# A change to a kernel

A Trainium2 kernel in raw Bass. Each change is traced through the code before it is run; then its result is given, and at the end why.

## The inputs

From the reference program:

~~~python
kernel_name = 'mk_gnn_preln_d2_gnn_r8_460af6'
~~~

The reference program's inputs, by name, type and shape:

~~~text
x: float32 [1250, 512]
src: int32 [21250]
dst: int32 [21250]
node_vec1: float32 [1250, 1]
L0_gnn_f_w1: float32 [64, 16]
L0_gnn_f_b1: float32 [16]
L0_gnn_f_w2: float32 [16, 16]
L0_gnn_f_b2: float32 [16]
L0_gnn_s1_w: float32 [4, 16, 512]
L0_gnn_s1_b: float32 [4, 512]
L0_gnn_b1_w: float32 [4, 16, 512]
L0_gnn_b1_b: float32 [4, 512]
L0_gnn_wq: float32 [4, 512, 512]
L0_gnn_bq: float32 [4, 512]
L0_gnn_wk: float32 [4, 512, 512]
L0_gnn_bk: float32 [4, 512]
L0_gnn_wv: float32 [4, 512, 512]
L0_gnn_bv: float32 [4, 512]
L0_gnn_wo: float32 [4, 512, 512]
L0_gnn_bo: float32 [4, 512]
L0_gnn_s2_w: float32 [4, 16, 512]
L0_gnn_s2_b: float32 [4, 512]
L0_gnn_b2_w: float32 [4, 16, 512]
L0_gnn_b2_b: float32 [4, 512]
L0_gnn_m_w1: float32 [4, 512, 512]
L0_gnn_m_b1: float32 [4, 512]
L0_gnn_m_w2: float32 [4, 512, 512]
L0_gnn_m_b2: float32 [4, 512]
L1_gnn_W1: float32 [512, 512]
L1_gnn_b1: float32 [512]
L1_gnn_W2: float32 [512, 512]
L1_gnn_b2: float32 [512]
~~~

## The kernel

This version passes the check below. Parts that the changes do not touch are left out, as marked.

~~~python
from contextlib import ExitStack
import concourse.bass as bass
from concourse import mybir
ALU = mybir.AluOpType
ACT = mybir.ActivationFunctionType
F32 = mybir.dt.float32
F32R = mybir.dt.float32r
F16 = mybir.dt.float16
BF16 = mybir.dt.bfloat16
I32 = mybir.dt.int32
AX_X = mybir.AxisListType.X
N = 1250
D = 512
E = 21250
L = 4
H = 4
DH = D // H
C = 16
NFREQ = 32
T = 125
NT = N // T
W = 2 * T
NC = NT // 2
KD = D // 128
EC = E // T
QUAD = 4
ECP = EC + QUAD
KC = 96
UNITS = 2 * H
EPS = 1e-5
SCALE = DH ** -0.5
BIG = 1e38
FLOOR = 1e30
MAGIC = 1.5 * 2.0 ** 23
COLS = [(0, 512), (512, 1024), (1024, N)]
PIECES = [(0, 4), (4, 8), (8, NT)]
AHEAD = 1
AHEAD_OF = "sb y yT yTp zC v_e ct ct_t ct_e bst_out bmask bdone ttr Te zB k_e Tp cnt_out q_st qg wa vt".split()
LOW_ROWS = 112
def build(nc, x, src, dst, node_vec1, f_w1, f_b1, f_w2, f_b2, s1_w, s1_b, b1_w, b1_b, wq, bq, wk, bk, wv, bv,
          wo, bo, s2_w, s2_b, b2_w, b2_b, m_w1, m_b1, m_w2, m_b2, g_W1, g_b1, g_W2, g_b2, out):
    counts_dram = nc.dram_tensor("counts_scratch", [N, N], F32, kind="Internal").ap()
    q_dram = nc.dram_tensor("q_scratch", [NC, 128, KD * W], F32, kind="Internal").ap()
    bias_dram = nc.dram_tensor("edge_bias_scratch", [N, N], F32, kind="Internal").ap()
    with ExitStack() as ctx:
        at = [(nc.sbuf_base + 31) // 32 * 32]
        def place(name, shape, dt, where):
            return nc.alloc_sbuf_tensor_at(name, shape, dt, offset=where)
        def region(nbytes):
            start = at[0]
            at[0] += (nbytes + 31) // 32 * 32
            assert at[0] <= nc.sbuf_usable_end, at[0]
            return start
        def sb(name, shape, dt=F32):
            n = 1
            for k in shape[1:]:
                n *= k
            return place(name, shape, dt, region(n * (2 if dt in (F16, BF16) else 4)))
        def sem(name):
            return ctx.enter_context(nc.semaphore(name))
# ... lines 61 to 63 left out
        V = place("V", [T, 2, NT, D], F32R, r_kv + 2 * 4 * KD * N)
        pbuf = sb("pbuf", [T, 2 * N])
        P = pbuf[:, :].rearrange("p (b n) -> p b n", b=2)
# ... lines 67 to 69 left out
        PT = place("PT", [T, 2, 2, NT, W], F32R, r_pt)
        wa = place("wa", [128, 3, 2, KD, D], F32R, r_pt)
        WV, WK, WQ = (wa[:, i] for i in range(3))
# ... lines 73 to 76 left out
        WO = wm[:, 0]
        wa_raw = place("wa_raw", [128, 3, KD, D], F32, r_kv)
        wmS = place("wmS", [128, 2, 2, KD, D], F32R, r_kv + 4 * 3 * KD * D)
        hT = place("hT", [128, 2, KD, W], F32R, r_kv + 4 * 7 * KD * D)
# ... lines 81 to 88 left out
        yT = place("yT", [128, 2, KD, W], F32R, r_qg)
# ... lines 90 to 113 left out
        def packer(start, end):
            cur = [start]
            def pack(name, shape, dt=F32):
                here = cur[0]
                n = 1
                for k in shape[1:]:
                    n *= k
                cur[0] += (n * (2 if dt in (F16, BF16) else 4) + 31) // 32 * 32
                assert cur[0] <= end + 31, (name, cur[0] - start)
                return place(name, shape, dt, here)
            return pack
# ... lines 125 to 177 left out
        ps = ctx.enter_context(nc.psum_tensor("ps", [128, 8, 512], F32))
# ... lines 179 to 182 left out
        ps_yT = ps[:, 4:6, :]
        ps_q = ps[:, 6:8, :]
# ... lines 185 to 195 left out
        def rows(ap2):
            return ((0, LOW_ROWS), (LOW_ROWS, T))
        def settled(eng):
            eng.sem_inc(s["settled"], 1)
        @block.sync
        def _(sp):
# ... lines 202 to 215 left out
            def load_w(slot, w, name):
                sp.dma_start(slot, w.rearrange("(k p) n -> p k n", p=128)).then_inc(s[name], 16)
            def lay(w, l):
                return w[bass.ds(l, 1)].rearrange("a k n -> (a k) n") if not isinstance(l, int) else w[l]
            def row(b, l):
                return b[bass.ds(l, 1), :] if not isinstance(l, int) else b[l:l + 1, :]
            def load_attn(l, to):
                load_w(to[:, 0], lay(wv, l), "ldA")
                load_w(to[:, 1], lay(wk, l), "ldA")
                load_w(to[:, 2], lay(wq, l), "ldA")
                sp.dma_start(bvb[:, :], row(bv, l).to_broadcast([T, D])).then_inc(s["ldA"], 16)
            def load_ln(l, sw, sbias, bw, bbias):
                for q in (0, 32, 64):
                    sp.dma_start(lnw[q:q + C, 0, :], lay(sw, l)).then_inc(s["ldLN"], 16)
                    sp.dma_start(lnw[q + C:q + C + 1, 0, :], row(sbias, l)).then_inc(s["ldLN"], 16)
                    sp.dma_start(lnw[q:q + C, 1, :], lay(bw, l)).then_inc(s["ldLN"], 16)
                    sp.dma_start(lnw[q + C:q + C + 1, 1, :], row(bbias, l)).then_inc(s["ldLN"], 16)
            def load_o(l):
                load_w(WO, lay(wo, l), "ldO")
                sp.dma_start(bob[:, :], row(bo, l).to_broadcast([T, D])).then_inc(s["ldO"], 16)
            def load_m(l):
                load_w(wm[:, 1], lay(m_w1, l), "ldM")
                load_w(wm[:, 2], lay(m_w2, l), "ldM")
                sp.dma_start(b2b[:, :], row(m_b2, l).to_broadcast([T, D])).then_inc(s["ldM"], 16)
            def load_bias(g, u):
                for a, b in ((0, LOW_ROWS), (LOW_ROWS, T)):
                    start = g * W + u * T + a
                    view = bias_dram[bass.ds(start, b - a), :] if not isinstance(g, int) else bias_dram[start:start + b - a, :]
                    sp.dma_start(bt[a:b, u, :], view).then_inc(s[f"st{u}"], 16)
            def q_view(c):
                return q_dram[c] if isinstance(c, int) else q_dram[bass.ds(c, 1)].rearrange("a p n -> (a p) n")
# ... lines 247 to 259 left out
            def load_x(c):
                for u in range(2):
                    sp.dma_start(xs[:, u, :], x[(2 * c + u) * T:(2 * c + u + 1) * T, :]).then_inc(s["g_x"], 16)
            def layer(l, last):
                with sp.Fori(0, NC) as c:
                    sp.wait_ge(s["q_e"], KD * (l * NC + c + 1))
                    sp.dma_start(q_view(c), qc_flat).then_inc(s["q_st"], 16)
                sp.wait_ge(s["q_mm"], KD * NC * (l + 1))
                settled(sp)
                for u in range(2):
                    load_bias(0, u)
                sp.wait_ge(s["q_st"], AHEAD + 16 * NC * (l + 1))
                settled(sp)
                sp.dma_start(qc_flat, q_view(0)).then_inc(s["q_ld"], 16)
                sp.wait_ge(s["lnS"], 2 * l + 1)
                settled(sp)
                load_ln(l, s2_w, s2_b, b2_w, b2_b)
                with sp.Fori(0, NC - 1) as g:
                    G = l * NC + g
                    sp.wait_ge(s["qg"], AHEAD + H * (G + 1))
                    sp.dma_start(qc_flat, q_view(g + 1)).then_inc(s["q_ld"], 16)
                    for u in range(2):
                        sp.wait_ge(s["ttr"], AHEAD + (UNITS * G + UNITS - 1 + u))
                        load_bias(g + 1, u)
                sp.wait_ge(s["lnS"], 2 * l + 2)
                settled(sp)
                if not last:
                    load_ln(l + 1, s1_w, s1_b, b1_w, b1_b)
                sp.wait_ge(s["PV"], H * NC * (l + 1))
                settled(sp)
                if not last:
                    load_attn(l + 1, wa_raw)
                else:
                    load_w(wa_raw[:, 0], g_W1, "ldA")
                    sp.dma_start(bvb[:, :], g_b2.rearrange("(a n) -> a n", a=1).to_broadcast([T, D])).then_inc(s["ldA"], 16)
                    load_x(0)
                sp.wait_ge(s["zB"], AHEAD + (2 * NC * (l + 1)))
                settled(sp)
                if not last:
                    load_o(l + 1)
                sp.wait_ge(s["zC"], AHEAD + (2 * NC * (l + 1)))
                if not last:
                    load_m(l + 1)
                else:
                    sp.wait_ge(s["wa"], AHEAD + 3 * L + 1)
                    load_w(W2[:, :, :], g_W2, "ldG")
# ... lines 306 to 319 left out
        def _(pool):
# ... lines 321 to 355 left out
            def split_wa(raw, l, i, loads=64):
                n = 3 * l + i
                pool.wait_ge(s["ldA"], 64 * l + loads)
                settled(pool)
                g.tensor_copy(wa[:, i, 0], raw[:, i]).then_inc(s["wa_hi"], 1)
                pool.wait_ge(s["wa_hi"], n + 1)
                settled(pool)
                g.tensor_tensor(wa[:, i, 1], raw[:, i], wa[:, i, 0].bitcast(F32), ALU.subtract).then_inc(s["wa"], 1)
# ... lines 364 to 367 left out
            def split_ln(i):
                pool.wait_ge(s["ldLN"], 192 * (i + 1))
                pool.wait_ge(s["sb"], AHEAD + NC * i)
                settled(pool)
                g.tensor_copy(lnS[:, :, :], lnw[:, :, :]).then_inc(s["lnhi"], 1)
                pool.wait_ge(s["lnhi"], i + 1)
                settled(pool)
                q = slice(32, 32 + C + 1)
                g.tensor_tensor(lnS[q, :, :], lnw[q, :, :], lnS[q, :, :].bitcast(F32), ALU.subtract).then_inc(s["lnS"], 1)
                pool.wait_ge(s["lnS"], i + 1)
                settled(pool)
            def cond_chunk(f, c):
                pool.wait_ge(s["sb"], AHEAD + f)
                settled(pool)
                g.tensor_copy(condc[:, :], condS[:, bass.ds(c * W, W)].bitcast(F32)).then_inc(s["condc"], 1)
# ... lines 383 to 385 left out
            with pool.Fori(0, NT) as t:
# ... lines 387 to 396 left out
                g.tensor_tensor(blk_bias[:, :, :], blk_mask[:, :, :], blk_ln[:, :, :], ALU.add).then_inc(s["bdone"], 1)
            def q_head(G, h):
                pool.wait_ge(s["q_ld"], 16 * (G + 1))
                settled(pool)
                g.tensor_copy(qg[:, 0, h, :], qc[:, h, :]).then_inc(s["qgh"], 1)
                pool.wait_ge(s["qgh"], H * G + h + 1)
                settled(pool)
                g.tensor_tensor(qg[:, 1, h, :], qc[:, h, :], qg[:, 0, h, :].bitcast(F32), ALU.subtract).then_inc(s["qg"], 1)
            def v_split(l, c):
                for u in range(2):
                    i = 2 * (l * NC + c) + u
                    pool.wait_ge(s["vt"], AHEAD + i + 1)
                    settled(pool)
                    vh = V[:, 0, bass.ds(2 * c + u, 1), :].rearrange("p a d -> p (a d)")
                    vl = V[:, 1, bass.ds(2 * c + u, 1), :].rearrange("p a d -> p (a d)")
                    g.tensor_copy(vh, ztmp[:, u, :]).then_inc(s["vhi"], 1)
                    pool.wait_ge(s["vhi"], i + 1)
                    g.tensor_tensor(vl, ztmp[:, u, :], vh.bitcast(F32), ALU.subtract).then_inc(s["v_e"], 1)
            def layer(l, last):
                with pool.Fori(0, NC - 1) as c:
                    cond_chunk(2 * NC * l + c + 1, c + 1)
                    v_split(l, c)
                v_split(l, NC - 1)
                pool.wait_ge(s["v_mm"], NC * (l + 1))
                settled(pool)
                for h in range(H):
                    q_head(l * NC, h)
                with pool.Fori(0, NC - 1) as g_:
                    G = l * NC + g_
                    for h in range(H):
                        pool.wait_ge(s["S"], UNITS * G + 2 * h + 2)
                        q_head(G + 1, h)
                split_ln(2 * l + 1)
                for c in range(NC):
                    cond_chunk(2 * NC * l + NC + c, c)
                    if c >= 2 and not (last and c > 2):
                        split_wa(wa_raw, l + 1, c - 2, 32 if last else 64)
                if not last:
                    split_ln(2 * l + 2)
                    cond_chunk(2 * NC * (l + 1), 0)
# ... lines 437 to 443 left out
        def _(act):
# ... lines 445 to 457 left out
            act.wait_ge(s["i_st"], 3)
            sc.activation(dis0[:, :], dis_a[:, :], ACT.Exp, scale=-0.5).then_inc(s["i_st"], 1)
            act.wait_ge(s["i_st"], 9)
            for t in range(NT):
                sc.activation(z[:, t, :], z[:, t, :], ACT.Relu, bias=dis_b[:, t:t + 1], scale=dis[:, t:t + 1]).then_inc(s["z0"], 1)
            with act.Fori(0, NT) as t:
                act.wait_ge(s["ct_mm"], t + 1)
                act.wait_ge(s["ct_t"], AHEAD + 3 * t)
                sc.activation(ct, ps_S, ACT.Copy, accum_out=deg[:, bass.ds(t, 1)]).then_inc(s["ct"], 1)
                act.wait_ge(s["cnt_out"], AHEAD + 16 * t)
                act.wait_ge(s["bmask"], AHEAD + t)
                for p, (a, b) in enumerate(PIECES):
                    act.wait_ge(s["ct_t"], AHEAD + (t * 3 + p + 1))
                    sc.activation(cblk[:, a:b, :], ps_T[0:T, p, 0:(b - a) * T].rearrange("p (t n) -> p t n", n=T),
                                  ACT.Copy).then_inc(s["ct_e"], 1)
                act.wait_ge(s["bmax"], t + 1)
                sc.activation(blk_ln[:, :, :], blk_max[:, :, :], ACT.Ln).then_inc(s["bln"], 1)
            def rsqrt0(f):
                act.wait_ge(s["stats"], f + 1)
                sc.activation(lnv[:, :], mv[:, :, 1], ACT.Ln, bias=eps[:, :]).then_inc(s["lnv"], 1)
                act.wait_ge(s["lnv"], f + 1)
                sc.activation(r0[:, :], lnv[:, :], ACT.Exp, scale=-0.5).then_inc(s["r0"], 1)
            def yT_out(f):
                act.wait_ge(s["yTp"], AHEAD + f + 1)
                sc.activation(yT[:, 0].rearrange("p (a k) n -> p a (k n)", a=2), ps_yT[:, :, 0:2 * W], ACT.Copy).then_inc(s["yThi"], 1)
            def q_out(l, c):
                act.wait_ge(s["q_st"], AHEAD + 16 * (l * NC + c))
                act.wait_ge(s["qg"], AHEAD + H * NC * l)
                for j in range(KD):
                    act.wait_ge(s["q_mm"], KD * (l * NC + c) + (j | 1) + 1)
                    sc.activation(qc[:, j, :], ps_q[:, j // 2, (j % 2) * W:(j % 2 + 1) * W], ACT.Identity,
                                  bias=cols[:, bass.ds(l * KD + j, 1)], scale=SCALE).then_inc(s["q_e"], 1)
            def k_out(l, c):
                for j in range(KD):
                    act.wait_ge(s["k_mm"], KD * (l * NC + c) + (j | 1) + 1)
                    sc.activation(kT[:, 0, j, bass.ds(c * W, W)], ps_yT[:, j // 2, (j % 2) * W:(j % 2 + 1) * W], ACT.Identity,
                                  bias=cols[:, bass.ds(l * KD + (L * KD + j), 1)]).then_inc(s["khi"], 1)
            def h_out(l, c):
                for j in range(KD):
                    act.wait_ge(s["h_mm"], KD * (l * NC + c) + (j | 1) + 1)
                    for o, name in ((hT[:, 0, j, :], "hhi"), (qc[:, j, :], "hraw")):
                        sc.activation(o, ps_q[:, j // 2, (j % 2) * W:(j % 2 + 1) * W], ACT.Relu,
                                      bias=cols[:, bass.ds(2 * L * KD + l * KD + j, 1)]).then_inc(s[name], 1)
            def split_m(l):
                act.wait_ge(s["ldM"], 48 * (l + 1))
                act.wait_ge(s["PV"], H * NC * (l + 1))
                for i in range(2):
                    sc.activation(wmS[:, i, 0], wm[:, 1 + i], ACT.Copy).then_inc(s["wm_hi"], 1)
            def exp_unit(U, u):
                act.wait_ge(s["ttr"], AHEAD + U + 1)
                if u is not None:
                    sc.activation(P[:, u, :], P[:, u, :], ACT.Exp, bias=nmx[:, u:u + 1], scale=-1.0,
                                  accum_out=den[:, u:u + 1]).then_inc(s["exp"], 1)
            def turn_out(U, h, u):
                for i, (a, b) in enumerate(PIECES):
                    act.wait_ge(s["Tp"], AHEAD + 3 * U + i + 1)
                    sc.activation(PT[:, h % 2, 0, a:b, u * T:(u + 1) * T],
                                  ps_T[0:T, i, 0:(b - a) * T].rearrange("p (t n) -> p t n", n=T), ACT.Copy).then_inc(s["Thi"], 1)
            def attn_out(G, h):
                act.wait_ge(s["PV"], H * G + h + 1)
                sc.activation(outTg[:, h, :], ps_q[:, h % 2, 0:W], ACT.Copy).then_inc(s["oT"], 1)
            def attn_group(G, last):
                for k in range(UNITS):
                    h, u = k // 2, k % 2
                    turn_out(UNITS * G + k, h, u)
                    if k + 2 < UNITS or not last:
                        exp_unit(UNITS * G + k + 2, u)
                    if u == 1 and h >= 1:
                        attn_out(G, h - 1)
                attn_out(G, H - 1)
            def layer(l):
                f = 2 * NC * l
                with act.Fori(0, NC - 1) as c:
                    yT_out(f + c)
                    rsqrt0(f + c + 1)
                    q_out(l, c)
                    k_out(l, c)
                yT_out(f + NC - 1)
                q_out(l, NC - 1)
                k_out(l, NC - 1)
                exp_unit(UNITS * NC * l, 0)
                exp_unit(UNITS * NC * l + 1, 1)
                with act.Fori(0, NC - 1) as g_:
                    attn_group(l * NC + g_, False)
                attn_group(l * NC + NC - 1, True)
                f2 = 2 * NC * l + NC
                rsqrt0(f2)
                split_m(l)
                with act.Fori(0, NC) as c:
                    yT_out(f2 + c)
                    rsqrt0(f2 + c + 1)
                    h_out(l, c)
            rsqrt0(0)
            with act.Fori(0, L) as l:
                layer(l)
            fg = 2 * NC * L
            act.wait_ge(s["g_dg"], 1)
            sc.activation(dis_a[:, :], dis_b[:, :], ACT.Ln).then_inc(s["g_dg"], 1)
            act.wait_ge(s["g_dg"], 2)
            sc.activation(dis0[:, :], dis_a[:, :], ACT.Exp, scale=-0.5).then_inc(s["g_dg"], 1)
            for c in range(NC):
                yT_out(fg + c)
                if c + 1 < NC:
                    rsqrt0(fg + c + 1)
            for j in range(KD):
                act.wait_ge(s["g_agd"], j + 1)
                sc.activation(aggT[:, j, :], aggT[:, j, :], ACT.Relu,
                              bias=cols[:, 3 * L * KD + j:3 * L * KD + j + 1]).then_inc(s["g_agT"], 1)
        @block.vector
        def _(dve):
# ... lines 568 to 574 left out
            v.tensor_copy(iota16[:, :], iota_i[:, :])
            v.tensor_scalar(freq[:, :], freq_i[:, :], 1.0 / 16, None, ALU.mult).then_inc(s["prefix"], 1)
            dve.wait_ge(s["prefix"], 2)
            dve.wait_ge(s["small_ld"], 16 * 5)
# ... lines 579 to 614 left out
            def tab_step(ins):
                n_tab[0] += 1
                ins.then_inc(s["tab"], 1)
                dve.wait_ge(s["tab"], n_tab[0])
            R = [rtab[:, i * NT:(i + 1) * NT] for i in range(6)]
# ... lines 620 to 671 left out
            def front_stats(f, c):
                for u in range(2):
                    e = v.bn_stats(stats[:, u, :], tile_of(c, u))
                e.then_inc(s["bn"], 1)
                dve.wait_ge(s["bn"], f + 1)
                settled(dve)
                for u in range(2):
                    e = v.bn_aggr(mv[:, u, :], stats[:, u, :])
                e.then_inc(s["stats"], 1)
            def tile_of(c, u):
                i = 2 * c + u
                return z[:, i, :] if isinstance(i, int) else z[:, bass.ds(i, 1), :].rearrange("p a d -> p (a d)")
            def front_norm(f, c):
                dve.wait_ge(s["r0"], f + 1)
                dve.wait_ge(s["stats"], f + 1)
                v.scalar_tensor_tensor(out=nt_a[:, :], in0=mv[:, :, 1], scalar=EPS, in1=r0[:, :], op0=ALU.add,
                                       op1=ALU.mult).then_inc(s["nw"], 1)
                dve.wait_ge(s["nw"], 4 * f + 1)
                v.tensor_tensor(nt_b[:, :], nt_a[:, :], r0[:, :], ALU.mult).then_inc(s["nw"], 1)
                dve.wait_ge(s["nw"], 4 * f + 2)
                v.tensor_scalar(nt_c[:, :], nt_b[:, :], -0.5, 1.5, ALU.mult, ALU.add).then_inc(s["nw"], 1)
                dve.wait_ge(s["nw"], 4 * f + 3)
                v.tensor_tensor(rstd[:, :], nt_c[:, :], r0[:, :], ALU.mult).then_inc(s["nw"], 1)
                dve.wait_ge(s["nw"], 4 * f + 4)
                for u in range(2):
                    e = v.tensor_scalar(xn[:, u, :], tile_of(c, u), mv[:, u, 0:1], rstd[:, u:u + 1], ALU.subtract, ALU.mult)
                e.then_inc(s["xn"], 1)
            def front_mod(f):
                dve.wait_ge(s["sb"], AHEAD + f + 1)
                dve.wait_ge(s["xn"], f + 1)
                dve.wait_ge(s["yTp"], AHEAD + f)
                for u in range(2):
                    e = v.scalar_tensor_tensor(out=y[:, u, :], in0=ps_sb[:, u, 0, :], scalar=1.0, in1=xn[:, u, :],
                                               op0=ALU.add, op1=ALU.mult)
                e.then_inc(s["ysc"], 1)
                dve.wait_ge(s["ysc"], f + 1)
                for u in range(2):
                    e = v.tensor_tensor(y[:, u, :], y[:, u, :], ps_sb[:, u, 1, :], ALU.add)
                e.then_inc(s["y"], 1)
            def yT_low(f):
                dve.wait_ge(s["yThi"], f + 1)
                v.tensor_tensor(yT[:, 1].rearrange("p (a k) n -> p a (k n)", a=2), ps_yT[:, :, 0:2 * W],
                                yT[:, 0].bitcast(F32).rearrange("p (a k) n -> p a (k n)", a=2), ALU.subtract).then_inc(s["yT"], 1)
            def h_low(l, c):
                for j in range(KD):
                    dve.wait_ge(s["hraw"], KD * (l * NC + c) + j + 1)
                    v.tensor_tensor(hT[:, 1, j, :], qc[:, j, :], hT[:, 0, j, :].bitcast(F32), ALU.subtract).then_inc(s["h_e"], 1)
            def split_m(l, i):
                dve.wait_ge(s["wm_hi"], 2 * l + i + 1)
                v.tensor_tensor(wmS[:, i, 1], wm[:, 1 + i], wmS[:, i, 0].bitcast(F32), ALU.subtract).then_inc(s["wmS"], 1)
            def k_out(l, c):
                for j in range(KD):
                    dve.wait_ge(s["khi"], KD * (l * NC + c) + (j | 1) + 1)
                    v.scalar_tensor_tensor(out=kT[:, 1, j, bass.ds(c * W, W)], in0=ps_yT[:, j // 2, (j % 2) * W:(j % 2 + 1) * W],
                                           scalar=cols[:, bass.ds(l * KD + (L * KD + j), 1)],
                                           in1=kT[:, 0, j, bass.ds(c * W, W)].bitcast(F32), op0=ALU.add,
                                           op1=ALU.subtract).then_inc(s["k_e"], 1)
            def v_out(l, c):
                dve.wait_ge(s["ldA"], 64 * (l + 1))
                dve.wait_ge(s["v_mm"], l * NC + c + 1)
                dve.wait_ge(s["v_e"], AHEAD + 2 * (l * NC + c))
                for u in range(2):
                    v.tensor_tensor(ztmp[:, u, :], ps_q[0:T, u, :], bvb[:, :], ALU.add).then_inc(s["vt"], 1)
            def score_max(G, U, u, first):
                dve.wait_ge(s["S"], U + 1)
                dve.wait_ge(s[f"st{u}"], 32 * (G + 1))
                if not first:
                    dve.wait_ge(s["Tp"], AHEAD + (3 * (U - 1)))
                settled(dve)
                v.tensor_tensor_reduce(out=P[:, u, :], in0=ps_S, in1=bt[:, u, :], scale=-1.0, scalar=FLOOR,
                                       op0=ALU.add, op1=ALU.min, accum_out=nmx[:, u:u + 1]).then_inc(s["ttr"], 1)
            def normalise(U, u):
                dve.wait_ge(s["exp"], U + 1)
                v.tensor_scalar(dmx[:, u:u + 1], den[:, u:u + 1], 1e-30, None, ALU.max).then_inc(s["dmx"], 1)
                dve.wait_ge(s["dmx"], U + 1)
                v.reciprocal(rden[:, u:u + 1], dmx[:, u:u + 1]).then_inc(s["rden"], 1)
                dve.wait_ge(s["rden"], U + 1)
                v.tensor_scalar(P[:, u, :], P[:, u, :], rden[:, u:u + 1], None, ALU.mult).then_inc(s["P"], 1)
            def turn_low(U, h, u):
                for i, (a, b) in enumerate(PIECES):
                    dve.wait_ge(s["Thi"], 3 * U + i + 1)
                    o = PT[:, h % 2, :, a:b, u * T:(u + 1) * T]
                    v.tensor_tensor(o[:, 1], ps_T[0:T, i, 0:(b - a) * T].rearrange("p (t n) -> p t n", n=T),
                                    o[:, 0].bitcast(F32), ALU.subtract).then_inc(s["Te"], 1)
            def attn_add(l, g_):
                dve.wait_ge(s["ldO"], 32 * (l + 1))
                G = l * NC + g_
                for u in range(2):
                    dve.wait_ge(s["wo_mm"], 2 * G + u + 1)
                    v.tensor_tensor(ztmp[:, u, :], ps_q[0:T, u, :], bob[:, :], ALU.add).then_inc(s["zt"], 1)
                for u in range(2):
                    dve.wait_ge(s["zt"], 2 * G + u + 1)
                    v.tensor_tensor(tile_of(g_, u), tile_of(g_, u), ztmp[:, u, :], ALU.add).then_inc(s["zB"], 1)
            def mlp_add(l, c):
                dve.wait_ge(s["ldM"], 48 * (l + 1))
                a = l * NC + c
                for u in range(2):
                    dve.wait_ge(s["o_mm"], 2 * a + u + 1)
                    v.tensor_tensor(ztmp[:, u, :], ps_q[0:T, u, :], b2b[:, :], ALU.add).then_inc(s["zct"], 1)
                for u in range(2):
                    dve.wait_ge(s["zct"], 2 * a + u + 1)
                    v.tensor_tensor(tile_of(c, u), tile_of(c, u), ztmp[:, u, :], ALU.add).then_inc(s["zC"], 1)
            def attn_chunk(l, g_, last):
                G = l * NC + g_
                for k in range(UNITS):
                    n = k + 2
                    if n < UNITS or not last:
                        score_max(G + n // UNITS, UNITS * G + n, n % 2, False)
                    turn_low(UNITS * G + k, k // 2, k % 2)
                    if n < UNITS or not last:
                        normalise(UNITS * G + n, n % 2)
                attn_add(l, g_)
            def front_relu(c):
                f = 2 * NC * L + c
                dve.wait_ge(s["g_x"], 32 * (c + 1))
                v.tensor_tensor(z[:, 2 * c:2 * c + 2, :], z[:, 2 * c:2 * c + 2, :], xs[:, :, :], ALU.add).then_inc(s["g_xz"], 1)
                dve.wait_ge(s["g_xz"], c + 1)
                front_stats(f, c)
                front_norm(f, c)
                dve.wait_ge(s["xn"], f + 1)
                dve.wait_ge(s["yTp"], AHEAD + f)
                v.tensor_scalar(y, xn, 0.0, None, ALU.max).then_inc(s["y"], 1)
            def layer(l, last):
                f = 2 * NC * l
                dve.wait_ge(s["zC"], AHEAD + f)
                settled(dve)
                with dve.Fori(0, NC - 1) as c:
                    yT_low(f + c)
                    front_stats(f + c + 1, c + 1)
                    front_norm(f + c + 1, c + 1)
                    k_out(l, c)
                    front_mod(f + c + 1)
                    v_out(l, c)
                yT_low(f + NC - 1)
                k_out(l, NC - 1)
                v_out(l, NC - 1)
                for u in range(2):
                    score_max(l * NC, UNITS * NC * l + u, u, True)
                    normalise(UNITS * NC * l + u, u)
                with dve.Fori(0, NC - 1) as g_:
                    attn_chunk(l, g_, False)
                attn_chunk(l, NC - 1, True)
                dve.wait_ge(s["zB"], AHEAD + f + 2 * NC)
                dve.wait_ge(s["Tp"], AHEAD + 3 * UNITS * NC * (l + 1))
                f2 = 2 * NC * l + NC
                front_stats(f2, 0)
                front_norm(f2, 0)
                front_mod(f2)
                split_m(l, 0)
                split_m(l, 1)
                with dve.Fori(0, NC - 1) as c:
                    yT_low(f2 + c)
                    front_stats(f2 + c + 1, c + 1)
                    front_norm(f2 + c + 1, c + 1)
                    h_low(l, c)
                    front_mod(f2 + c + 1)
                    mlp_add(l, c)
                yT_low(f2 + NC - 1)
                dve.wait_ge(s["zC"], AHEAD + f + 2 * (NC - 1))
                if last:
                    front_relu(0)
                    h_low(l, NC - 1)
                else:
                    front_stats(f2 + NC, 0)
                    front_norm(f2 + NC, 0)
                    h_low(l, NC - 1)
                    front_mod(f2 + NC)
                mlp_add(l, NC - 1)
            dve.wait_ge(s["z0"], NT)
            dve.wait_ge(s["ct_t"], AHEAD + 3 * NT)
            front_stats(0, 0)
            front_norm(0, 0)
            front_mod(0)
            with dve.Fori(0, L - 1) as l:
                layer(l, False)
            layer(L - 1, True)
            v.tensor_scalar(dis_b[:, :], deg[:, :], 1.0, None, ALU.add).then_inc(s["g_dg"], 1)
            dve.wait_ge(s["g_dg"], 3)
            v.tensor_tensor(dis_a[:, :], dis_b[:, :], dis0[:, :], ALU.mult).then_inc(s["g_dg"], 1)
# ... lines 851 to 857 left out
            fg = 2 * NC * L
            dve.wait_ge(s["zC"], AHEAD + fg)
            for c in range(NC):
                yT_low(fg + c)
                if c + 1 < NC:
                    front_relu(c + 1)
                for u in range(2):
                    dve.wait_ge(s["g_hs_mm"], 2 * c + u + 1)
                    v.tensor_scalar(hs[:, 2 * c + u, :], ps_q[0:T, u, :], dis[:, 2 * c + u:2 * c + u + 1], None,
                                    ALU.mult).then_inc(s["g_hs"], 1)
            dve.wait_ge(s["wa"], AHEAD + 3 * L + 1)
            for t in range(NT):
                e = v.tensor_scalar(diags[:, t * T:(t + 1) * T], ident[0:T, 0:T], dis[:, t:t + 1], None, ALU.mult)
            e.then_inc(s["g_diag"], 1)
# ... lines 872 to 882 left out
            for t in range(NT):
                dve.wait_ge(s["g_hs_mm"], NT + t + 1)
                v.tensor_scalar(hs[:, t, :], ps_q[0:T, t % 2, :], dis[:, t:t + 1], None, ALU.mult).then_inc(s["g_hs"], 1)
            for t in range(NT):
                dve.wait_ge(s["g_ft"], t + 1)
# ... lines 888 to 892 left out
        def _(pe):
# ... lines 894 to 923 left out
            with pe.Fori(0, NT) as t:
# ... lines 925 to 942 left out
                for p, (a, b) in enumerate(PIECES):
                    for m in range(a, b):
                        e = turn(ps_T[0:T, p, (m - a) * T:(m - a + 1) * T], ct[:, m * T:(m + 1) * T], ident[0:T, 0:T])
                    e.then_inc(s["ct_t"], 1)
            def product(out_, lhs, rhs, start, stop):
                for i, (a, b) in enumerate(((0, 0), (0, 1), (1, 0))):
                    e = mm(out_, lhs(a), rhs(b), start=start and i == 0, stop=stop and i == 2)
                return e
            def scale_bias(f, i):
                pe.wait_ge(s["condc"], f + 1)
                pe.wait_ge(s["lnS"], i + 1)
                pe.wait_ge(s["y"], AHEAD + f)
                for u in range(2):
                    for a in range(2):
                        e = mm(ps_sb[:, u, a, :], condc[:, u * T:(u + 1) * T], lnS[:, a, :], start=True, stop=True)
                e.then_inc(s["sb"], 1)
            def turn_y(f, k_e=None):
                pe.wait_ge(s["y"], AHEAD + f + 1)
                pe.wait_ge(s["yT"], AHEAD + f)
                if k_e is not None:
                    pe.wait_ge(s["k_e"], AHEAD + k_e)
                for k in range(KD):
                    for u in range(2):
                        o = (k % 2) * W + u * T
                        e = turn(ps_yT[:, k // 2, o:o + T], y[:, u, k * 128:(k + 1) * 128], ident[0:T, 0:T])
                e.then_inc(s["yTp"], 1)
            def features(out_banks, w, rhs, name):
                for j in range(KD):
                    for k in range(KD):
                        e = product(out_banks[:, j // 2, (j % 2) * W:(j % 2 + 1) * W], lambda i: w[:, i, k, j * 128:(j + 1) * 128],
                                    lambda i: rhs[:, i, k, :], k == 0, k == KD - 1)
                    e.then_inc(s[name], 1)
            def nodes(u, lhs, w):
                for k in range(KD):
                    e = product(ps_q[0:T, u, :], lambda i: lhs[:, i, k, u * T:(u + 1) * T], lambda i: w[:, i, k, :],
                                k == 0, k == KD - 1)
                return e
            def project(l, c, more):
                a, f = l * NC + c, 2 * NC * l + c
                pe.wait_ge(s["yT"], AHEAD + f + 1)
                pe.wait_ge(s["wa"], AHEAD + 3 * (l + 1))
                pe.wait_ge(s["vt"], AHEAD + 2 * a)
                features(ps_q, WQ, yT, "q_mm")
                features(ps_yT, WK, yT, "k_mm")
                if more:
                    scale_bias(f + 1, 2 * l)
                pe.wait_ge(s["q_e"], KD * (a + 1))
                for u in range(2):
                    e = nodes(u, yT, WV)
                e.then_inc(s["v_mm"], 1)
                if more:
                    turn_y(f + 1, KD * (a + 1))
            def mlp(l, c, next_norm):
                a, f = l * NC + c, 2 * NC * l + NC + c
                pe.wait_ge(s["yT"], AHEAD + f + 1)
                pe.wait_ge(s["wmS"], 2 * l + 1)
                pe.wait_ge(s["zC"], AHEAD + 2 * a)
                features(ps_q, wmS[:, 0], yT, "h_mm")
                if next_norm is not None:
                    scale_bias(f + 1, next_norm)
                pe.wait_ge(s["h_e"], KD * (a + 1))
                pe.wait_ge(s["wmS"], 2 * l + 2)
                for u in range(2):
                    nodes(u, hT, wmS[:, 1]).then_inc(s["o_mm"], 1)
                turn_y(f + 1)
            def scores(G, U, h, u):
                pe.wait_ge(s["qg"], AHEAD + (H * G + h + 1))
                pe.wait_ge(s["ttr"], AHEAD + U)
                for a, b in COLS:
                    e = product(psf[0:T, a:b], lambda i: qg[:, i, h, u * T:(u + 1) * T], lambda i: kT[:, i, h, a:b], True, True)
                e.then_inc(s["S"], 1)
            def turn_probs(U, u):
                pe.wait_ge(s["P"], U + 1)
                pe.wait_ge(s["Te"], AHEAD + 3 * U)
                for p, (a, b) in enumerate(PIECES):
                    for m in range(a, b):
                        e = turn(ps_T[0:T, p, (m - a) * T:(m - a + 1) * T], P[:, u, m * T:(m + 1) * T], ident[0:T, 0:T])
                    e.then_inc(s["Tp"], 1)
            def attend(G, h, part):
                ms = (range(0, NT // 2), range(NT // 2, NT), range(NT))[part]
                if part != 1:
                    pe.wait_ge(s["Te"], AHEAD + 3 * UNITS * G + 3 * (2 * h + 2))
                    if h < 2:
                        pe.wait_ge(s["zB"], AHEAD + 2 * G)
                    else:
                        pe.wait_ge(s["oT"], H * G + h - 1)
                for m in ms:
                    e = product(ps_q[:, h % 2, 0:W], lambda i: V[:, i, m, h * DH:(h + 1) * DH], lambda i: PT[:, h % 2, i, m, :],
                                m == 0, m == NT - 1)
                if part != 0:
                    e.then_inc(s["PV"], 1)
            def attn_group(l, g_, last):
                G = l * NC + g_
                for k in range(UNITS):
                    n = k + 2
                    if n < UNITS or not last:
                        scores(G + n // UNITS, UNITS * G + n, n % UNITS // 2, n % 2)
                    turn_probs(UNITS * G + k, k % 2)
                    if k >= 2:
                        attend(G, k // 2 - 1, k % 2)
                attend(G, H - 1, 2)
                pe.wait_ge(s["oT"], H * (G + 1))
                pe.wait_ge(s["ldO"], 32 * (l + 1))
                for u in range(2):
                    for k in range(KD):
                        e = mm(ps_q[0:T, u, :], outTg[:, k, u * T:(u + 1) * T], WO[:, k, :], start=(k == 0), stop=(k == KD - 1))
                    e.then_inc(s["wo_mm"], 1)
            def layer(l, last):
                pe.wait_ge(s["zC"], AHEAD + 2 * NC * l)
                settled(pe)
                with pe.Fori(0, NC - 1) as c:
                    project(l, c, True)
                project(l, NC - 1, False)
                pe.wait_ge(s["k_e"], AHEAD + KD * NC * (l + 1))
                pe.wait_ge(s["v_e"], AHEAD + 2 * NC * (l + 1))
                for u in range(2):
                    scores(l * NC, UNITS * NC * l + u, 0, u)
                with pe.Fori(0, NC - 1) as g_:
                    attn_group(l, g_, False)
                attn_group(l, NC - 1, True)
                pe.wait_ge(s["ttr"], AHEAD + UNITS * NC * (l + 1))
                pe.wait_ge(s["Te"], AHEAD + 3 * UNITS * NC * (l + 1))
                scale_bias(2 * NC * l + NC, 2 * l + 1)
                turn_y(2 * NC * l + NC)
                pe.wait_ge(s["zB"], AHEAD + 2 * NC * (l + 1))
                settled(pe)
                with pe.Fori(0, NC - 1) as c:
                    mlp(l, c, 2 * l + 1)
                mlp(l, NC - 1, None if last else 2 * l + 2)
# ... lines 1072 to 1078 left out
            pe.wait_ge(s["wa"], AHEAD + 3 * L + 1)
            pe.wait_ge(s["zC"], AHEAD + 2 * NC * L)
            for c in range(NC):
                pe.wait_ge(s["yT"], AHEAD + fg + c + 1)
                pe.wait_ge(s["g_hs"], 2 * c)
                for u in range(2):
                    nodes(u, yT, WV).then_inc(s["g_hs_mm"], 1)
                if c + 1 < NC:
                    turn_y(fg + c + 1)
# ... lines 1088 to 1119 left out
_P = "L0_gnn_"
_INS = ["x", "src", "dst", "node_vec1"] + [_P + n for n in (
    "f_w1 f_b1 f_w2 f_b2 s1_w s1_b b1_w b1_b wq bq wk bk wv bv wo bo s2_w s2_b b2_w b2_b m_w1 m_b1 m_w2 m_b2").split()] + [
    "L1_gnn_W1", "L1_gnn_b1", "L1_gnn_W2", "L1_gnn_b2"]
def kernel(**inputs):
# ... lines 1125 to 1130 left out
    for name in _INS:
        a = _np.ascontiguousarray(inputs[name])
        arrays[f"in_{name}_dram"] = a
        args.append(nc.dram_tensor(f"in_{name}_dram", a.shape, _mybir.dt.from_np(a.dtype), kind="ExternalInput").ap())
    args.append(nc.dram_tensor("out_0_dram", (N, D), F32, kind="ExternalOutput").ap())
# ... lines 1136 to 1139 left out
~~~

## The check

Each version is built for the chip and then run in the instruction-level simulator with its race detector on. The run must end, and the outputs must be finite and agree with the reference within bounds. A version can fail by a data race, a semaphore race, a deadlock, NaN or inf, wrong values, a read of memory that it has not written, or a refusal by the build. The simulator fills memory that was never written with NaN and refuses most reads of bytes that still belong to an earlier tile. The race detector takes semaphore waits and drains, with what follows from them, as order. Queue order serves between TensorE's matmuls and transposes, except in the row-tile case below; on another engine it does not order a compute instruction's write after an earlier compute instruction's read, whatever the distance. It also counts as data races, when nothing orders them, two engines on one PSUM bank and 32-partition quadrant, reads included; two matmuls from different row tiles of one tiling mode into one bank and quadrant; and two Pool instructions in which different Q7 cores both read or both write the same 16 partitions, the cores being counted from each operand's start partition. A wait on an engine's compute instruction covers its earlier compute instructions. Most reads of SBUF or PSUM bytes last written under another tensor's name are refused, padding included.

## Change 1, to the kernel above

~~~diff
--- before.py
+++ after.py
@@ -416,10 +416,11 @@
                 with pool.Fori(0, NC - 1) as c:
                     cond_chunk(2 * NC * l + c + 1, c + 1)
                     v_split(l, c)
-                v_split(l, NC - 1)
                 pool.wait_ge(s["v_mm"], NC * (l + 1))
                 settled(pool)
-                for h in range(H):
+                q_head(l * NC, 0)
+                v_split(l, NC - 1)
+                for h in range(1, H):
                     q_head(l * NC, h)
                 with pool.Fori(0, NC - 1) as g_:
                     G = l * NC + g_
@@ -478,8 +479,10 @@
                 act.wait_ge(s["lnv"], f + 1)
                 sc.activation(r0[:, :], lnv[:, :], ACT.Exp, scale=-0.5).then_inc(s["r0"], 1)
             def yT_out(f):
-                act.wait_ge(s["yTp"], AHEAD + f + 1)
-                sc.activation(yT[:, 0].rearrange("p (a k) n -> p a (k n)", a=2), ps_yT[:, :, 0:2 * W], ACT.Copy).then_inc(s["yThi"], 1)
+                for a in range(2):
+                    act.wait_ge(s["yTp"], AHEAD + 2 * f + a + 1)
+                    sc.activation(yT[:, 0, 2 * a:2 * a + 2].rearrange("p k n -> p (k n)"), ps_yT[:, a, 0:2 * W],
+                                  ACT.Copy).then_inc(s["yThi"], 1)
             def q_out(l, c):
                 act.wait_ge(s["q_st"], AHEAD + 16 * (l * NC + c))
                 act.wait_ge(s["qg"], AHEAD + H * NC * l)
@@ -516,12 +519,14 @@
             def attn_out(G, h):
                 act.wait_ge(s["PV"], H * G + h + 1)
                 sc.activation(outTg[:, h, :], ps_q[:, h % 2, 0:W], ACT.Copy).then_inc(s["oT"], 1)
-            def attn_group(G, last):
+            def attn_group(G, last, norm=None):
                 for k in range(UNITS):
                     h, u = k // 2, k % 2
                     turn_out(UNITS * G + k, h, u)
                     if k + 2 < UNITS or not last:
                         exp_unit(UNITS * G + k + 2, u)
+                    if last and k == UNITS - 1:
+                        rsqrt0(norm)
                     if u == 1 and h >= 1:
                         attn_out(G, h - 1)
                 attn_out(G, H - 1)
@@ -539,9 +544,8 @@
                 exp_unit(UNITS * NC * l + 1, 1)
                 with act.Fori(0, NC - 1) as g_:
                     attn_group(l * NC + g_, False)
-                attn_group(l * NC + NC - 1, True)
                 f2 = 2 * NC * l + NC
-                rsqrt0(f2)
+                attn_group(l * NC + NC - 1, True, f2)
                 split_m(l)
                 with act.Fori(0, NC) as c:
                     yT_out(f2 + c)
@@ -699,7 +703,7 @@
             def front_mod(f):
                 dve.wait_ge(s["sb"], AHEAD + f + 1)
                 dve.wait_ge(s["xn"], f + 1)
-                dve.wait_ge(s["yTp"], AHEAD + f)
+                dve.wait_ge(s["yTp"], AHEAD + 2 * f)
                 for u in range(2):
                     e = v.scalar_tensor_tensor(out=y[:, u, :], in0=ps_sb[:, u, 0, :], scalar=1.0, in1=xn[:, u, :],
                                                op0=ALU.add, op1=ALU.mult)
@@ -709,9 +713,11 @@
                     e = v.tensor_tensor(y[:, u, :], y[:, u, :], ps_sb[:, u, 1, :], ALU.add)
                 e.then_inc(s["y"], 1)
             def yT_low(f):
-                dve.wait_ge(s["yThi"], f + 1)
-                v.tensor_tensor(yT[:, 1].rearrange("p (a k) n -> p a (k n)", a=2), ps_yT[:, :, 0:2 * W],
-                                yT[:, 0].bitcast(F32).rearrange("p (a k) n -> p a (k n)", a=2), ALU.subtract).then_inc(s["yT"], 1)
+                for a in range(2):
+                    dve.wait_ge(s["yThi"], 2 * f + a + 1)
+                    v.tensor_tensor(yT[:, 1, 2 * a:2 * a + 2].rearrange("p k n -> p (k n)"), ps_yT[:, a, 0:2 * W],
+                                    yT[:, 0, 2 * a:2 * a + 2].bitcast(F32).rearrange("p k n -> p (k n)"),
+                                    ALU.subtract).then_inc(s["yT"], 1)
             def h_low(l, c):
                 for j in range(KD):
                     dve.wait_ge(s["hraw"], KD * (l * NC + c) + j + 1)
@@ -768,6 +774,8 @@
                 for u in range(2):
                     dve.wait_ge(s["o_mm"], 2 * a + u + 1)
                     v.tensor_tensor(ztmp[:, u, :], ps_q[0:T, u, :], b2b[:, :], ALU.add).then_inc(s["zct"], 1)
+                    if u == 0:
+                        yT_low(2 * NC * l + NC + c + 1)
                 for u in range(2):
                     dve.wait_ge(s["zct"], 2 * a + u + 1)
                     v.tensor_tensor(tile_of(c, u), tile_of(c, u), ztmp[:, u, :], ALU.add).then_inc(s["zC"], 1)
@@ -780,7 +788,8 @@
                     turn_low(UNITS * G + k, k // 2, k % 2)
                     if n < UNITS or not last:
                         normalise(UNITS * G + n, n % 2)
-                attn_add(l, g_)
+                if not last:
+                    attn_add(l, g_)
             def front_relu(c):
                 f = 2 * NC * L + c
                 dve.wait_ge(s["g_x"], 32 * (c + 1))
@@ -789,20 +798,19 @@
                 front_stats(f, c)
                 front_norm(f, c)
                 dve.wait_ge(s["xn"], f + 1)
-                dve.wait_ge(s["yTp"], AHEAD + f)
+                dve.wait_ge(s["yTp"], AHEAD + 2 * f)
                 v.tensor_scalar(y, xn, 0.0, None, ALU.max).then_inc(s["y"], 1)
             def layer(l, last):
                 f = 2 * NC * l
                 dve.wait_ge(s["zC"], AHEAD + f)
                 settled(dve)
                 with dve.Fori(0, NC - 1) as c:
-                    yT_low(f + c)
                     front_stats(f + c + 1, c + 1)
                     front_norm(f + c + 1, c + 1)
                     k_out(l, c)
                     front_mod(f + c + 1)
                     v_out(l, c)
-                yT_low(f + NC - 1)
+                    yT_low(f + c + 1)
                 k_out(l, NC - 1)
                 v_out(l, NC - 1)
                 for u in range(2):
@@ -811,22 +819,24 @@
                 with dve.Fori(0, NC - 1) as g_:
                     attn_chunk(l, g_, False)
                 attn_chunk(l, NC - 1, True)
-                dve.wait_ge(s["zB"], AHEAD + f + 2 * NC)
+                f2 = 2 * NC * l + NC
+                dve.wait_ge(s["zB"], AHEAD + f + 2 * (NC - 1))
                 dve.wait_ge(s["Tp"], AHEAD + 3 * UNITS * NC * (l + 1))
-                f2 = 2 * NC * l + NC
                 front_stats(f2, 0)
                 front_norm(f2, 0)
                 front_mod(f2)
                 split_m(l, 0)
+                attn_add(l, NC - 1)
+                yT_low(f2)
                 split_m(l, 1)
+                dve.wait_ge(s["zB"], AHEAD + f + 2 * NC)
+                settled(dve)
                 with dve.Fori(0, NC - 1) as c:
-                    yT_low(f2 + c)
                     front_stats(f2 + c + 1, c + 1)
                     front_norm(f2 + c + 1, c + 1)
                     h_low(l, c)
                     front_mod(f2 + c + 1)
                     mlp_add(l, c)
-                yT_low(f2 + NC - 1)
                 dve.wait_ge(s["zC"], AHEAD + f + 2 * (NC - 1))
                 if last:
                     front_relu(0)
@@ -842,6 +852,7 @@
             front_stats(0, 0)
             front_norm(0, 0)
             front_mod(0)
+            yT_low(0)
             with dve.Fori(0, L - 1) as l:
                 layer(l, False)
             layer(L - 1, True)
@@ -858,13 +869,14 @@
             fg = 2 * NC * L
             dve.wait_ge(s["zC"], AHEAD + fg)
             for c in range(NC):
-                yT_low(fg + c)
                 if c + 1 < NC:
                     front_relu(c + 1)
                 for u in range(2):
                     dve.wait_ge(s["g_hs_mm"], 2 * c + u + 1)
                     v.tensor_scalar(hs[:, 2 * c + u, :], ps_q[0:T, u, :], dis[:, 2 * c + u:2 * c + u + 1], None,
                                     ALU.mult).then_inc(s["g_hs"], 1)
+                if c + 1 < NC:
+                    yT_low(fg + c + 1)
             dve.wait_ge(s["wa"], AHEAD + 3 * L + 1)
             for t in range(NT):
                 e = v.tensor_scalar(diags[:, t * T:(t + 1) * T], ident[0:T, 0:T], dis[:, t:t + 1], None, ALU.mult)
@@ -958,31 +970,35 @@
                 e.then_inc(s["sb"], 1)
             def turn_y(f, k_e=None):
                 pe.wait_ge(s["y"], AHEAD + f + 1)
-                pe.wait_ge(s["yT"], AHEAD + f)
+                pe.wait_ge(s["yT"], AHEAD + 2 * f)
                 if k_e is not None:
                     pe.wait_ge(s["k_e"], AHEAD + k_e)
                 for k in range(KD):
                     for u in range(2):
                         o = (k % 2) * W + u * T
                         e = turn(ps_yT[:, k // 2, o:o + T], y[:, u, k * 128:(k + 1) * 128], ident[0:T, 0:T])
-                e.then_inc(s["yTp"], 1)
-            def features(out_banks, w, rhs, name):
+                    if k % 2:
+                        e.then_inc(s["yTp"], 1)
+            def features(out_banks, w, rhs, name, f=None):
                 for j in range(KD):
                     for k in range(KD):
+                        if f is not None and j == 0 and k % 2 == 0:
+                            pe.wait_ge(s["yT"], AHEAD + 2 * f + k // 2 + 1)
                         e = product(out_banks[:, j // 2, (j % 2) * W:(j % 2 + 1) * W], lambda i: w[:, i, k, j * 128:(j + 1) * 128],
                                     lambda i: rhs[:, i, k, :], k == 0, k == KD - 1)
                     e.then_inc(s[name], 1)
-            def nodes(u, lhs, w):
+            def nodes(u, lhs, w, blocks=None):
                 for k in range(KD):
+                    if blocks is not None:
+                        pe.wait_ge(s["h_e"], blocks + k + 1)
                     e = product(ps_q[0:T, u, :], lambda i: lhs[:, i, k, u * T:(u + 1) * T], lambda i: w[:, i, k, :],
                                 k == 0, k == KD - 1)
                 return e
             def project(l, c, more):
                 a, f = l * NC + c, 2 * NC * l + c
-                pe.wait_ge(s["yT"], AHEAD + f + 1)
                 pe.wait_ge(s["wa"], AHEAD + 3 * (l + 1))
                 pe.wait_ge(s["vt"], AHEAD + 2 * a)
-                features(ps_q, WQ, yT, "q_mm")
+                features(ps_q, WQ, yT, "q_mm", f)
                 features(ps_yT, WK, yT, "k_mm")
                 if more:
                     scale_bias(f + 1, 2 * l)
@@ -994,17 +1010,16 @@
                     turn_y(f + 1, KD * (a + 1))
             def mlp(l, c, next_norm):
                 a, f = l * NC + c, 2 * NC * l + NC + c
-                pe.wait_ge(s["yT"], AHEAD + f + 1)
                 pe.wait_ge(s["wmS"], 2 * l + 1)
                 pe.wait_ge(s["zC"], AHEAD + 2 * a)
-                features(ps_q, wmS[:, 0], yT, "h_mm")
+                features(ps_q, wmS[:, 0], yT, "h_mm", f)
                 if next_norm is not None:
                     scale_bias(f + 1, next_norm)
-                pe.wait_ge(s["h_e"], KD * (a + 1))
+                pe.wait_ge(s["hraw"], KD * (a + 1))
                 pe.wait_ge(s["wmS"], 2 * l + 2)
-                for u in range(2):
-                    nodes(u, hT, wmS[:, 1]).then_inc(s["o_mm"], 1)
+                nodes(0, hT, wmS[:, 1], KD * a).then_inc(s["o_mm"], 1)
                 turn_y(f + 1)
+                nodes(1, hT, wmS[:, 1]).then_inc(s["o_mm"], 1)
             def scores(G, U, h, u):
                 pe.wait_ge(s["qg"], AHEAD + (H * G + h + 1))
                 pe.wait_ge(s["ttr"], AHEAD + U)
@@ -1040,6 +1055,10 @@
                     turn_probs(UNITS * G + k, k % 2)
                     if k >= 2:
                         attend(G, k // 2 - 1, k % 2)
+                if last:
+                    pe.wait_ge(s["ttr"], AHEAD + UNITS * NC * (l + 1))
+                    pe.wait_ge(s["Te"], AHEAD + 3 * UNITS * NC * (l + 1))
+                    scale_bias(2 * NC * l + NC, 2 * l + 1)
                 attend(G, H - 1, 2)
                 pe.wait_ge(s["oT"], H * (G + 1))
                 pe.wait_ge(s["ldO"], 32 * (l + 1))
@@ -1054,15 +1073,13 @@
                     project(l, c, True)
                 project(l, NC - 1, False)
                 pe.wait_ge(s["k_e"], AHEAD + KD * NC * (l + 1))
+                for u in range(2):
+                    scores(l * NC, UNITS * NC * l + u, 0, u)
                 pe.wait_ge(s["v_e"], AHEAD + 2 * NC * (l + 1))
-                for u in range(2):
-                    scores(l * NC, UNITS * NC * l + u, 0, u)
+                settled(pe)
                 with pe.Fori(0, NC - 1) as g_:
                     attn_group(l, g_, False)
                 attn_group(l, NC - 1, True)
-                pe.wait_ge(s["ttr"], AHEAD + UNITS * NC * (l + 1))
-                pe.wait_ge(s["Te"], AHEAD + 3 * UNITS * NC * (l + 1))
-                scale_bias(2 * NC * l + NC, 2 * l + 1)
                 turn_y(2 * NC * l + NC)
                 pe.wait_ge(s["zB"], AHEAD + 2 * NC * (l + 1))
                 settled(pe)
@@ -1079,7 +1096,7 @@
             pe.wait_ge(s["wa"], AHEAD + 3 * L + 1)
             pe.wait_ge(s["zC"], AHEAD + 2 * NC * L)
             for c in range(NC):
-                pe.wait_ge(s["yT"], AHEAD + fg + c + 1)
+                pe.wait_ge(s["yT"], AHEAD + 2 * (fg + c + 1))
                 pe.wait_ge(s["g_hs"], 2 * c)
                 for u in range(2):
                     nodes(u, yT, WV).then_inc(s["g_hs_mm"], 1)
~~~

### Trace

1. Hunks, in order.
 - Pool `layer`: `q_head(l*NC, 0)` moves ahead of the last `v_split`. Touches qg, V, ztmp and the semaphores v_mm, q_ld, vt, v_e.
 - ACT `yT_out`: two halves, each on one bank of ps_yT (banks 4 and 5). yTp and yThi now count 2 per front.
 - ACT `attn_group` gains `norm`: `rsqrt0(norm)` runs at k = 7 of the last group, before `attn_out(G, 2)`.
 - DVE `front_mod` and `front_relu`: the yTp wait becomes `AHEAD + 2 * f`.
 - DVE `yT_low`: two halves, yT counts 2 per front.
 - DVE `mlp_add`: `yT_low(2*NC*l + NC + c + 1)` goes between the two u adds.
 - DVE `attn_chunk`: the last group skips `attn_add`; `layer` calls it later, after `split_m(l, 0)`.
 - DVE `layer`: each `yT_low` moves one front earlier in program order, and `yT_low(0)` goes before layer 0. The graph tail loses its leading `yT_low(fg + c)` and gains `yT_low(fg + c + 1)`.
 - PE `turn_y`, `features`, `nodes`, `project`, `mlp`: waits per half or per block; `nodes(1)` goes after `turn_y`.
 - PE `attn_group`: `scale_bias` for the second norm goes before the last `attend`. The v_e wait goes after the first scores. The tail's yT wait is doubled.

2. Pool order. `pool.wait_ge(s["v_mm"], NC*(l+1))` stands before `q_head`, and yT shares `r_qg` with qg. v_mm of chunk 4 comes after the Q, K and V products, which are PE's last readers of yT. The last `v_split` waits on vt, which DVE gives after v_mm, and needs nothing from qg. PE's first scores need only qg = AHEAD + 1, and `attend` still follows the v_e wait. This hunk is ordered.

3. Half counts of yT. For f = 0, `turn_y(0)` raises yTp to AHEAD+1 after bank 4 and AHEAD+2 after bank 5; `yT_out` waits for AHEAD+2f+a+1, that is 2 and then 3. yThi goes to 1 and 2, `yT_low` waits for 1 and 2, and yT reaches AHEAD+2. `turn_y(1)` waits for AHEAD+2. For f = 7 the values are yThi 15 and 16, and yT AHEAD+16. ACT reads bank 4 while PE still writes bank 5, and those are different banks. `features(..., f)` waits for half 0 at k = 0 and half 1 at k = 2 of j = 0, so `features(ps_yT, WK, ...)` starts only after both halves of ps_yT have been read. The counts agree.

4. Projection loop. DVE for c = 0: stats(f+1), norm(f+1), `k_out`, `front_mod`, `v_out`, `yT_low(f+1)`. PE: Q, K, `scale_bias`, V, `turn_y(f+1, KD*(a+1))`. ACT: `yT_out(f)`, rsqrt0(f+1), `q_out`, `k_out`, then `yT_out(f+1)` in the next trip (c = 3 is followed by the calls after the loop). `yT_low(f+1)` needs PE's `turn_y` and ACT's next `yT_out`; neither needs anything DVE does later. The loop advances.

5. Last attention group. At k = 7 ACT does `turn_out`, then `rsqrt0(f2)`, which needs stats. DVE gives stats after its last `turn_low`, zB at AHEAD + f + 8 (four groups added) and the last Tp; all of these are available by then. PE's `attend(G, 3, 2)` needs Te and oT at H*G+2, which `attn_out(1)` at k = 5 gave. `scale_bias` waits for the ttr and Te totals before writing ps_sb. DVE's `split_m(l, 0)` needs wm_hi, which ACT gives after PV; `attn_add` needs wo_mm; `yT_low(f2)` needs PE's `turn_y(f2)` and ACT's first MLP `yT_out`. No cycle appears. Where xn, y and the statistics are placed is left out of the print, so their aliases with attention buffers cannot be followed.

6. MLP, middle trip (c = 1). PE waits for all four hraw, so ACT has finished reading banks 6 and 7. `nodes(0)` then waits for h_e block by block and writes bank 6; `turn_y` writes banks 4 and 5; `nodes(1)` writes bank 7. DVE's `mlp_add` reads bank 6 after o_mm = 2a+1, does `yT_low(f+1)`, then reads bank 7. ACT reaches `yT_out(f2+2)` as the first call of its next trip, after `h_out(l, 1)`. `h_out(l, 2)` waits for h_mm, later in PE order than `nodes(1)`. This is ordered.

7. MLP, last trip of layers 0 to 2. `mlp_add(l, 4)` calls `yT_low(2*NC*l + 10)`, which is the next layer's front 0. Which ACT call feeds it? `yT_out(f + 0)` of the next `act.Fori` trip, reached directly after `h_out(l, 4)`. PE's `turn_y(f+1)` stands between the two `nodes`, and y comes from `front_mod(f2 + NC)`, which precedes `mlp_add`. It closes.

8. MLP, last trip of the last layer (l = 3, L = 4, NC = 5). `mlp_add(3, 4)` calls `yT_low(30 + 5 + 4 + 1)` = `yT_low(40)`, with fg = 40. Its first line is `dve.wait_ge(s["yThi"], 2 * f + a + 1)`, that is 81. Fronts 0 to 39 give exactly 80 increments, so `yT_out(40)` is needed. Where does ACT issue it? After the layer loop ACT runs `act.wait_ge(s["g_dg"], 1)`, the Ln, `act.wait_ge(s["g_dg"], 2)`, the Exp, and only then `for c in range(NC): yT_out(fg + c)`.

9. Who raises g_dg to 1? On DVE, `v.tensor_scalar(dis_b[:, :], deg[:, :], 1.0, None, ALU.add).then_inc(s["g_dg"], 1)` comes after `layer(L - 1, True)`, whose last call is `mlp_add(l, NC - 1)`. Could g_dg start ahead? It is not among the names in AHEAD_OF. Could an unseen increment exist? The printed count is full: DVE gives 1, ACT's Ln gives 2, ACT's Exp gives 3, and DVE waits for 3. So DVE waits for yThi = 81 inside `mlp_add`, ACT waits for g_dg = 1, and each increment lies behind the other's wait. Before the change `yT_low(fg)` stood in the tail loop, after the `dis_b` instruction, so there was no cycle.

10. Does any later hunk loosen this? No hunk touches the ACT tail or the g_dg lines. PE finishes `turn_y(40)` and `nodes(1)`, but DVE never adds the second half, so zC stays short and the PE and SP tails stop as well.

11. Weighing. The circular wait between DVE and ACT at the end of layer 3 holds on every schedule. The remaining doubt is an earlier race through the unprinted placements of step 5, for which no printed line gives evidence. The forecast is that the run hangs when the last layer hands over to the graph tail.

Verdict before the run: it deadlocks (chance of passing: 3 in 100).

### Result

The version deadlocked.

~~~text
DeadlockException: Deadlock detected!
simulate(): machine quiescent with 28 timeline(s) still parked — deadlock:
  core 0 I-1174: parked on SemWait { wait: SyncWait { sync_type: semaphore, id: 204, ant_name: Some("zC"), wait_mode: sem_ge_imm, wait_value: Some(41), wait_reg: None }, receive_overhead_ns: 35 }
  core 0 I-1922: parked on SemWait { wait: SyncWait { sync_type: semaphore, id: 209, ant_name: Some("g_dg"), wait_mode: sem_ge_imm, wait_value: Some(1), wait_reg: None }, receive_overhead_ns: 8 }
  core 0 I-4104: parked on SemWait { wait: SyncWait { sync_type: semaphore, id: 196, ant_name: Some("yThi"), wait_mode: sem_ge_imm, wait_value: Some(81), wait_reg: None }, receive_overhead_ns: 7 }
[cut]
~~~

## Trying a fix

Steps 8 and 9 found it: I-4104 waits for yThi 81, I-1922 for g_dg 1, and I-1174 for zC 41 follows. ACT must issue `yT_out(fg)` before its g_dg wait; hoisting it keeps the early `yT_low` and moves no degree arithmetic.

~~~diff
--- before.py
+++ after.py
@@ -556,4 +556,5 @@
                 layer(l)
             fg = 2 * NC * L
+            yT_out(fg)
             act.wait_ge(s["g_dg"], 1)
             sc.activation(dis_a[:, :], dis_b[:, :], ACT.Ln).then_inc(s["g_dg"], 1)
@@ -561,5 +562,6 @@
             sc.activation(dis0[:, :], dis_a[:, :], ACT.Exp, scale=-0.5).then_inc(s["g_dg"], 1)
             for c in range(NC):
-                yT_out(fg + c)
+                if c > 0:
+                    yT_out(fg + c)
                 if c + 1 < NC:
                     rsqrt0(fg + c + 1)
~~~

`yT_out(40)` needs only yTp 82 and 83, which `turn_y(40)` gives between the two `nodes` calls. It raises yThi to 81 and 82, so DVE can finish `mlp_add(3, 4)` and reach g_dg. The guard keeps one call per front, so later counts agree. The remaining risk is a race that the hang hid, or an unprinted alias or count in the tail; printed orders show neither, which leaves a pass more likely. Chance of passing: 82 in 100.

The patched version passed the check.

The pass confirms that issuing `yT_out(fg)` ahead of the `g_dg` wait removes the cycle and leaves nothing that the check reports; the patched version was not run on a chip. The patch cures the fault and keeps the whole change. The hoist adds no dependency to ACT's degree Ln: the change had already put the `dis_b` instruction, whose increment the Ln waits for, behind `yT_low(40)`, which needs both halves of `yT_out(40)`. The printed lines show another place to mend: `mlp_add` could skip `yT_low(40)` in the last trip of the last layer, and the call could stand in the tail after the `dis_b` instruction, as before the change. That was not run, and no hunk was tested alone.

## Why change 1 failed

The rule comes from the code: each engine issues its stream in order, so two waits hang when each one's increment stands behind the other. The starting kernel had the same ACT order, but its `yT_low(fg + c)` stood after the `dis_b` instruction, which protected it. The Trainium skill's page on debugging hangs lists unsatisfiable semaphore waits as a cause, so a chip would hang too (not run).

The trace in hindsight. Steps 8 and 9 decided it, by the right cause; 81 against 80 recounts correctly.

Step 2 is false in "PE's first scores need only qg = AHEAD + 1": `scores` also waits for `ttr` at `AHEAD + U`, and the `qg` value is AHEAD + 1 in layer 0 alone, AHEAD + 20·l + 1 in general. The conclusion of that step stands.

Step 1 is inexact in "each `yT_low` moves one front earlier in program order". In the projection loop the issue order is unchanged: `yT_low(f + c + 1)` still stands directly after `v_out(l, c)`. In the MLP loop it moves only ahead of the second `ztmp` addition and the `zC` additions of `mlp_add(l, c)`.

Step 9's question about an unseen `g_dg` increment touched left-out lines; the parked wait at 1 settles that none arrived. Step 5 left the aliases of xn, y and the statistics open. The deadlock does not settle them, but the patched version keeps those accesses and passed the check.

To carry over. When a consumer call is moved earlier in its engine's stream, find where the producer engine issues the matching call, and whether a wait in front of it depends on something the consumer issues later. Where the move crosses the end of a loop or layer, trace the last trip of the last layer as well.
